# Decoder layer: decayed linear attention, retention cross-attention, shared and routed experts

A Trainium2 kernel in Tile, and a series of changes to it. Each change is traced through the code, then its result is given.

The kernel traces much of its work as Python generators (`attn`, `split`, `keys`, `gates`, `xattn`, `route` and others), and `run(gens, ORDER)` steps them in the sequence that `ORDER` spells. In `attn`, TensorE forms the projections into PSUM tiles of tag `mm`, using high and low F32R parts of `x` and the weights for every product not listed in `PLAIN`; ScalarE and VectorE apply the feature map, VectorE runs the decayed scans, and `xs` and `xt` are then updated in place. Routing, the shared expert and the 64 routed experts follow; expert weights are loaded into numbered tags of `ringb` and `ringc`, and token rows are gathered by indirect DMA. Dependences between accesses to a tile are tracked in traced order, and those not already covered become semaphore waits, except between two TensorE instructions, which get queue order only. A tile takes a slot of its tag at its first write, and the slot returns when its last access is done.

## The inputs

The reference program's inputs, by name, type and shape:

~~~text
x: float32 [4, 256, 256]
ctx_2048: float32 [4, 256, 256]
L0_attn_w_qkv: float32 [256, 768]
L0_attn_w_out: float32 [256, 256]
L0_attn_decay_param: float32 [16]
L0_xattn_Wh: float32 [2, 128, 128]
L0_xattn_wg_w: float32 [256, 256]
L0_xattn_wo_w: float32 [256, 256]
L0_xattn_gn_gamma: float32 [256]
L0_xattn_gn_beta: float32 [256]
L0_ffn_gate_w: float32 [64, 256]
L0_ffn_w_gate_up: float32 [64, 352, 256]
L0_ffn_w_down: float32 [64, 256, 176]
L0_ffn_ws_gate_up: float32 [704, 256]
L0_ffn_ws_down: float32 [256, 352]
~~~

## The kernel

This version passes the check below. Parts that the changes do not touch are left out, as marked.

~~~python
from contextlib import ExitStack
import concourse.bass as bass
import concourse.tile as tile
from concourse import mybir
from concourse.masks import make_identity
from concourse._compat import with_exitstack
F32 = mybir.dt.float32
F16 = mybir.dt.float16
F32R = mybir.dt.float32r
I32 = mybir.dt.int32
AF = mybir.ActivationFunctionType
ALU = mybir.AluOpType
AX = mybir.AxisListType
PSUM = bass.MemoryType.PSUM
DRAM = bass.MemoryType.DRAM
B, T, H = 4, 256, 256
NT = B * T
NQ = NT // 128
NE, TOPK, FF = 64, 6, 176
F0 = 112
FR = FF - F0
SFF = 352
XW = H + NE
NACC = 2
KO = 4
KH = 2 * KO
NRA = 0
NWARM = 40
NRB, NR = 14, 16
PACE = 65
AH = 6
LT, LG, LD = 3, 2, 1
NL = 3
XB = 3
GBE = ("a", "a")
PLAIN = {(0, 1)}
RESPE = False
ADDW = (lambda nc: nc.gpsimd, lambda nc: nc.gpsimd)
POWX, ACTA, ACTB = True, (0,1), (0,1)
ORDER = "00057163220k10a2021d31c230211b03a31A2d3b1c23C3sDsBwywyxwxxkzyzzwxwxryrzyrzRPhrhRXRRVvRhrhSHSeHeHHSEEQSS"
BIG = 3.0e38
@with_exitstack
def tile_decoder(ctx: ExitStack, tc: tile.TileContext, xtok, xT, ctxT, wqkv, wout, dec, wh, whT, wg, wo,
                 gb, gateT, wgu, wd0, wd1, wsgu, wsd, dn, cst, hsel, out):
    nc = tc.nc
    pers = ctx.enter_context(tc.tile_pool(name="pers", bufs=1))
    ringa = ctx.enter_context(tc.tile_pool(name="ringa", bufs=1))
    small = ctx.enter_context(tc.tile_pool(name="small", bufs=2))
    rt = ctx.enter_context(tc.tile_pool(name="rt", bufs=1))
    mm = ctx.enter_context(tc.tile_pool(name="mm", bufs=4, space=PSUM))
    tr = ctx.enter_context(tc.tile_pool(name="tr", bufs=2, space=PSUM))
    yp = ctx.enter_context(tc.tile_pool(name="yp", bufs=2, space=PSUM))
    dram = ctx.enter_context(tc.tile_pool(name="dram", bufs=1, space=DRAM))
    t1s = ExitStack()
    t1 = t1s.enter_context(tc.tile_pool(name="t1", bufs=1))
    work = t1s.enter_context(tc.tile_pool(name="work", bufs=3))
    def load(src, shape, name, pool=None, eng=None):
        t = (pool or pers).tile(shape, F32, name=name)
        (eng or nc.sync).dma_start(t, src)
        return t
    nc.scalar.preload_act_table_set("natural_log_exp_and_others")
    xs = pers.tile([128, NQ, H], F32, name="xs")
    xt = pers.tile([128, 2, NT], F32, name="xt")
    wqkv_s = t1.tile([128, 2, 3 * H], F32, name="wqkv_s")
    ctxT_s = t1.tile([128, 2, NT], F32, name="ctxT_s")
    dec_s = load(dec, [128, 2], "dec_s", small, nc.scalar)
    whT_s = load(whT, [128, 2, 128], "whT_s", t1, nc.scalar)
    hsel_s = load(hsel, [128, 2, 16], "hsel_s", t1, nc.scalar)
    for k in range(2):
        nc.sync.dma_start(xt[:, k, 0:T], xT[:, k, 0:T])
        nc.sync.dma_start(wqkv_s[:, k, H:2 * H], wqkv[:, k, H:2 * H])
    for i in (0, 2):
        nc.sync.dma_start(wqkv_s[:, :, i * H:(i + 1) * H], wqkv[:, :, i * H:(i + 1) * H])
    for b in range(1, B):
        nc.sync.dma_start(xt[:, :, b * T:b * T + T], xT[:, :, b * T:b * T + T])
    wout_s = load(wout, [128, 2, H], "wout_s", t1)
    for b in range(B):
        cs = slice(b * T, b * T + T)
        nc.sync.dma_start(xs.rearrange("p (s b) h -> p s b h", s=2)[:, :, b, :],
                          xtok.rearrange("p (s b) h -> p s b h", s=2)[:, :, b, :])
        nc.sync.dma_start(ctxT_s[:, :, cs], ctxT[:, :, cs])
        if b == 0:
            wh_s = load(wh, [128, 2, 128], "wh_s", t1)
    wg_s = load(wg, [128, 2, H], "wg_s", t1)
    dn_s = load(dn, [128, 2, 384], "dn_s", t1)
    gb_s = load(gb, [128, 2, 2], "gb_s", t1)
    wo_s = load(wo, [128, 2, H], "wo_s", t1)
    gateT_s = load(gateT, [128, 2, NE], "gateT_s", rt)
    cst_s = load(cst, [128, cst.shape[1]], "cst_s", rt)
    tmp_pools = ExitStack()
    pool = {"shw": tmp_pools.enter_context(tc.tile_pool(name="shw", bufs=1, side="right"))}
    wsgu_s = load(wsgu, [128, 2, 2 * SFF], "wsgu_s", pool["shw"])
    wsd_s = load(wsd, [128, 3, H], "wsd_s", pool["shw"])
    zero = rt.tile([128, XW], F32, name="zero")
    nc.gpsimd.memset(zero, 0.0)
    xtab = dram.tile([NT + 128, XW], F32, name="xtab")
    nc.sync.dma_start(xtab[NT:NT + 128, :], zero)
    accs = []
    for i in range(NACC):
        acc = dram.tile([NT + 128, H], F32, name=f"acc{i}")
        if i:
            nc.sync.dma_start(acc[0:NT, :].rearrange("(p a) h -> p a h", p=128),
                                zero[:, None, 0:H].to_broadcast([128, NT // 128, H]))
        nc.sync.dma_start(acc[NT:NT + 128, :], zero[:, 0:H])
        accs.append(acc)
    rings, place = [ringa], {}
    def expert_tiles(j):
        place[j] = n = j if j < NR else place[(j - NR) * PACE // (NE + KH - 1 - NR)]
        pool = rings[(n >= NRA) + (n >= NRA + NRB)]
        g = pool.tile([128, 2, 2 * FF], F32, name="wgu_t", tag=f"wgu{n}")
        a = pool.tile([F0, H], F32, name="wd0_t", tag=f"wda{n}")
        r = pool.tile([FR, H], F32, name="wd1_t", tag=f"wdb{n}")
        return g, a, r
    def load_expert(e, tiles):
        g, a, r = tiles
        if isinstance(e, int):
            e = bass.ds(e, 1)
        else:
            e = bass.ds(e, 1)
        nc.sync.dma_start(g, wgu[e].rearrange("o p k f -> p (o k) f"))
        nc.sync.dma_start(a, wd0[e].rearrange("o p f -> p (o f)"))
        nc.sync.dma_start(r, wd1[e].rearrange("o p f -> p (o f)"))
        return tiles
    ident = pers.tile([128, 128], F32, name="ident")
    ones_h = rt.tile([128, 128], F16, name="ones_h")
    nc.vector.memset(ones_h, 1.0)
    make_identity(nc, ident)
    AT = t1.tile([128, 2, 2, T], F32, name="AT")
    nc.gpsimd.memset(AT[:, :, 1, 0:128], 1.0)
    dcy = small.tile([128, 2], F32, name="dcy", bufs=1)
    nc.scalar.activation(dcy, dec_s, AF.Exp, scale=-1.0)
    nc.vector.tensor_scalar(dcy, dcy, 1.0, None, ALU.add)
    nc.vector.reciprocal(dcy, dcy)
    dct = t1.tile([128, 2, T], F32, name="dct")
    nc.gpsimd.memset(dct, 1.0)
    for c in range(2):
        nc.vector.tensor_scalar(dct[:, c, :], dct[:, c, :], dcy[:, c:c + 1], None, ALU.mult)
        nc.vector.memset(dct[:, c, 0:1], 0.0)
    co = [0]
    def cslice(n):
        s = cst_s[:, co[0]:co[0] + n]
        co[0] += n
        return s
    def half(src, shape, name):
        t = rt.tile(shape, F16, name=name)
        nc.gpsimd.tensor_copy(t, src)
        return t
    tri_h = half(cslice(128), [128, 128], "tri_h")
# ... lines 149 to 158 left out
    for e in (1e-5, 1e-3):
        eps_t[e] = pers.tile([128, 1], F32, name=f"eps{len(eps_t)}")
        nc.gpsimd.memset(eps_t[e], e)
    nhalf = pers.tile([128, 8], F32, name="nhalf")
    nc.gpsimd.memset(nhalf, -0.5)
    def rsqrt(var, n, eps):
        v = small.tile([128, n], F32, name="rs_v")
        y = small.tile([128, n], F32, name="rs_y")
        t = small.tile([128, n], F32, name="rs_t")
        nc.scalar.activation(y, var, AF.Ln, bias=eps_t[eps])
        nc.scalar.activation(y, y, AF.Exp, scale=-0.5)
        nc.vector.tensor_scalar(v, var, eps, -0.5, ALU.add, ALU.mult)
        nc.vector.tensor_tensor(t, y, y, ALU.mult)
        nc.vector.tensor_tensor(t, t, v, ALU.mult)
        nc.vector.scalar_tensor_tensor(y, t, 1.5, y, ALU.add, ALU.mult)
        return y
    def rs_power(mv, eps):
        v, ng, r, nm = (small.tile([128, 2], F32, name=f"rp_{k}", bufs=4) for k in ("v", "g", "r", "n"))
        nc.vector.tensor_scalar(v, mv[:, :, 1], eps, None, ALU.add)
        nc.vector.tensor_scalar(ng, mv[:, :, 0], -1.0, None, ALU.mult)
        nc.gpsimd.tensor_tensor(r, v, nhalf[:, 0:2], ALU.pow)
        nc.gpsimd.tensor_tensor(nm, ng, r, ALU.mult)
        return r, nm
    def stats(srcs):
        mv = small.tile([128, len(srcs), 2], F32, name="ln_mv", tag="ln_mv", bufs=4)
        for i, s in enumerate(srcs):
            st = small.tile([128, 6], F32, name="ln_st", tag="ln_st", bufs=4)
            nc.vector.bn_stats(st, s)
            nc.vector.bn_aggr(mv[:, i, :], st)
        return mv
    def normalise(dsts, srcs, mv, eps, act, by=None):
        r, nm = by or (rsqrt(mv[:, :, 1], len(srcs), eps), None)
        if act and nm is None:
            nm = small.tile([128, len(srcs)], F32, name="ln_nm", tag="ln_nm")
            nc.vector.scalar_tensor_tensor(nm, mv[:, :, 0], -1.0, r, ALU.mult, ALU.mult)
        for i, (d, s) in enumerate(zip(dsts, srcs)):
            if i in act:
                nc.scalar.activation(d, s, AF.Identity, bias=nm[:, i:i + 1], scale=r[:, i:i + 1])
            else:
                nc.vector.tensor_scalar(d, s, mv[:, i, 0:1], r[:, i:i + 1], ALU.subtract, ALU.mult)
    KT = t1.tile([128, 2, NT], F32, name="KT")
    V = t1.tile([128, 2, 2, B, 128], F32, name="V")
    W = t1.tile([128, 2, 2, B, T], F32, name="W")
    ps = tr.tile([128, 128], F32, name="ps_warm", tag="tr")
    for _ in range(NWARM):
        nc.tensor.matmul(ps, ones_h, ones_h, start=True, stop=True)
    gm2 = t1.tile([128, 2, 128], F32, name="gm2")
    ps = tr.tile([128, 2, 128], F32, name="ps_wh", tag="tr")
# ... lines 207 to 209 left out
    def flat(t):
        return t.rearrange("p c t -> p (c t)")
    wsgu_h = pool["shw"].tile([128, 2, 2 * SFF], F32R, name="wsgu_h")
    wsd_h = pool["shw"].tile([128, 3, H], F32R, name="wsd_h")
    wsgu_l = pool["shw"].tile([128, 2, 2 * SFF], F32R, name="wsgu_l")
    wsd_l = pool["shw"].tile([128, 3, H], F32R, name="wsd_l")
    def shared_weights():
        for w, hi, lo in ((wsgu_s, wsgu_h, wsgu_l), (wsd_s, wsd_h, wsd_l)):
            nc.scalar.copy(hi, w)
            nc.gpsimd.tensor_tensor(lo, w, hi, ALU.subtract)
            yield
    sps = [yp.tile([128, 384], F32, name=f"ps_s{h}", tag="yp") for h in range(2)]
    wq_h = t1.tile([128, 2, 3 * H], F32R, name="wq_h")
    wq_l = t1.tile([128, 2, 3 * H], F32R, name="wq_l")
    xparts = {}
    def split_x(b, eng):
        xparts[b] = hi, lo = [work.tile([128, 2, T], F32R, name=f"x_{k}", tag=f"x_{k}", bufs=XB) for k in "hl"]
        src = xt[:, :, b * T:b * T + T]
        nc.scalar.copy(hi, src)
        eng.tensor_tensor(lo, src, hi, ALU.subtract)
    def split(b):
        split_x(b, nc.gpsimd)
        yield
    def split_w(i, eng):
        o = slice(i * H, i * H + H)
        nc.scalar.copy(wq_h[:, :, o], wqkv_s[:, :, o])
        eng.tensor_tensor(wq_l[:, :, o], wqkv_s[:, :, o], wq_h[:, :, o], ALU.subtract)
    def attn(b):
        cs = slice(b * T, b * T + T)
        blk = [slice(b * T + st * 128, b * T + st * 128 + 128) for st in range(2)]
        def qkv(i):
            ps = mm.tile([128, 2, T], F32, name="ps_qkv", tag="mm")
            xh, xl = xparts.get(b, (None, None))
            pairs = [(wqkv_s, xt[:, :, cs])] if (b, i) in PLAIN else [(wq_h, xh), (wq_l, xh), (wq_h, xl)]
            for c in range(2):
                for n, (w, x_) in enumerate(pairs):
                    for k in range(2):
                        nc.tensor.matmul(ps[:, c, :], w[:, k, i * H + c * 128:i * H + c * 128 + 128], x_[:, k, :],
                                         start=(n == k == 0), stop=(n == len(pairs) - 1 and k == 1))
            return ps
        def phi(ps, i):
            f = work.tile([128, 2, T], F32, name="f_t", tag=f"f{i}")
            e = work.tile([128, 2, T], F32, name="e_t", tag="e_t")
            r = work.tile([128, 2, T], F32, name="r_t", tag="r_t")
            nc.scalar.activation(e, ps, AF.Exp)
            nc.scalar.activation(r, ps, AF.Relu)
            nc.vector.scalar_tensor_tensor(f, e, 1.0, r, ALU.min, ALU.add)
            return f
        kf = phi(qkv(1), 1)
        if b == 0:
            split_x(0, nc.vector)
            for i in (0, 2, 1):
                split_w(i, nc.vector)
        yield
        qf = phi(qkv(0), 0)
        ks = work.tile([128, 2, T], F32, name="ks", tag="ks")
        nc.vector.tensor_tensor_scan(flat(ks), flat(dct), flat(kf), 0.0, ALU.mult, ALU.add)
        nc.gpsimd.tensor_tensor(ks, qf, ks, ALU.mult)
        yield
        kvs = work.tile([128, 2, T], F32, name="kvs", tag="kvs")
        nc.vector.tensor_tensor(kf, kf, qkv(2), ALU.mult)
        nc.vector.tensor_tensor_scan(flat(kvs), flat(dct), flat(kf), 0.0, ALU.mult, ALU.add)
        nc.gpsimd.tensor_tensor(kvs, qf, kvs, ALU.mult)
        yield
        ps = tr.tile([128, 2, 16], F32, name="ps_den", tag="tr")
# ... lines 275 to 278 left out
        rec = small.tile([128, 2, 16], F32, name="rec")
        nc.vector.tensor_scalar(rec, ps, 1e-6, None, ALU.max)
        nc.vector.reciprocal(rec, rec)
        rx = work.tile([128, 2, 2, 128], F32, name="rx")
# ... lines 283 to 285 left out
        ps = tr.tile([128, 2, T], F32, name="ps_rec", tag="tr")
# ... lines 287 to 290 left out
        yield
        xb = [xs[:, st * 4 + b, :] for st in range(2)]
        ps = mm.tile([128, 2, H], F32, name="ps_o", tag="mm")
        for st in range(2):
            for c in range(2):
                nc.tensor.matmul(ps[:, st, :], kvs[:, c, st * 128:st * 128 + 128], wout_s[:, c, :],
                                 start=(c == 0), stop=(c == 1))
            nc.vector.tensor_tensor(xb[st], ps[:, st, :], xb[st], ALU.add)
        normalise(xb, xb, stats(xb), 1e-5, (0,))
        yield
        ps = tr.tile([128, 2, T], F32, name="ps_x1t", tag="tr")
        for k in range(2):
            for st in range(2):
                nc.tensor.transpose(ps[:, k, st * 128:st * 128 + 128], xb[st][:, k * 128:(k + 1) * 128], ident)
        nc.scalar.copy(xt[:, :, cs], ps)
        yield
        for h in range(2):
            for tt in range(2):
                o, s0 = (0, 0) if tt == 0 else (256, 128)
                nc.tensor.matmul(sps[h][:, o:o + T - s0], KT[:, h, blk[tt]], xt[:, h, b * T + s0:b * T + T],
                                 start=(b == 0 and tt == 0), stop=(b == B - 1 and tt == 1))
        yield
    def keys(b):
        cs = slice(b * T, b * T + T)
        ps = mm.tile([128, 2, T], F32, name="ps_k", tag="mm")
        for h in range(2):
            nc.tensor.matmul(ps[:, h, :], gm2[:, h, :], ctxT_s[:, h, cs], start=True, stop=True)
        nc.scalar.copy(KT[:, :, cs], ps)
        yield
        ps = mm.tile([128, 2, 2, 128], F32, name="ps_v", tag="mm")
# ... lines 321 to 325 left out
    def gates(b):
        cs = slice(b * T, b * T + T)
        ps = mm.tile([128, 2, T], F32, name="ps_w", tag="mm")
        for m in range(2):
            for k in range(2):
                nc.tensor.matmul(ps[:, m, :], wg_s[:, k, m * 128:(m + 1) * 128], xt[:, k, cs],
                                 start=(k == 0), stop=(k == 1))
        w = work.tile([128, 2, T], F32, name="w_t", tag="e_t")
        nc.scalar.activation(w, ps, AF.Relu)
        for m in range(2):
            for i, eng in enumerate(GBE):
                if eng == "a":
                    nc.scalar.activation(W[:, i, m, b, :], w[:, m, :], AF.Copy, scale=gb_s[:, m, i:i + 1])
                else:
                    getattr(nc, eng).tensor_scalar(W[:, i, m, b, :], w[:, m, :], gb_s[:, m, i:i + 1], None, ALU.mult)
        yield
    def run(gens, order):
        for c in order:
            next(gens[c], None)
    M_h = pers.tile([128, NQ, NE], F16, name="M_h")
    wtab = pers.tile([128, NQ, NE], F32, name="wtab")
    hots = []
    def weights_of_keys():
        for h in range(2):
            ab = work.tile([128, 512], F32, name="ab", tag="ks")
            nc.scalar.activation(ab[:, 0:384], sps[h], AF.Abs)
            for tt in range(2):
                o, s0 = (0, 0) if tt == 0 else (256, 128)
                n = T - s0
                nc.vector.tensor_tensor(AT[:, h, tt, s0:T], ab[:, o:o + n], dn_s[:, h, o:o + n], ALU.mult)
                nc.vector.tensor_scalar(AT[:, h, tt, s0:T], AT[:, h, tt, s0:T], 1.0, None, ALU.max)
            yield
    def xattn(st, i):
        q0 = st * 4 + 2 * i
        ps = mm.tile([128, 2, H], F32, name="ps_ov", tag="mm")
# ... lines 361 to 367 left out
        n_t = work.tile([128, 2, H], F32, name="n_t")
        mv = stats(ob)
        normalise([n_t[:, b, :] for b in range(2)], ob, mv, 1e-3, ACTA, rs_power(mv, 1e-3) if POWX else None)
        yield
        ps = tr.tile([128, 2, 2, 128], F32, name="ps_nt", tag="tr")
# ... lines 373 to 375 left out
        y = work.tile([128, 2, 2, 128], F32, name="y_t", tag="r_t")
# ... lines 377 to 380 left out
        yield
        xq = xs[:, q0:q0 + 2, :]
        xb = [xs[:, q0 + b, :] for b in range(2)]
        ps = yp.tile([128, 2, H], F32, name="ps_wo", tag="yp")
        if RESPE:
            nc.tensor.matmul(ps, ident, xq, start=True, stop=False)
        for b in range(2):
            for m in range(2):
                nc.tensor.matmul(ps[:, b, :], y[:, m, b, :], wo_s[:, m, :], start=(m == 0 and not RESPE),
                                 stop=(b == m == 1 if RESPE else m == 1))
        zb = [ps[:, b, :] for b in range(2)] if RESPE else xb
        if not RESPE:
            nc.vector.tensor_tensor(xq, ps, xq, ALU.add)
        mv = stats(zb)
        normalise(xb, zb, mv, 1e-5, ACTB, rs_power(mv, 1e-5) if POWX else None)
        yield
        ps = tr.tile([128, 2, 2, 128], F32, name="ps_x2t", tag="tr")
        for k in range(2):
            for b in range(2):
                nc.tensor.transpose(ps[:, k, b, :], xb[b][:, k * 128:(k + 1) * 128], ident)
        nc.scalar.copy(xt[:, :, q0 * 128:q0 * 128 + 256].rearrange("p k (b s) -> p k b s", b=2), ps)
        yield
    ha, hb, ab, ex, zs, lgs, nmx = {}, {}, {}, {}, {}, {}, {}
    def quad(st):
        return slice(st * 4, st * 4 + 4)
    def route(st):
        qs = quad(st)
        ps = mm.tile([128, 4, NE], F32, name="ps_l", tag="mm")
        for i in range(4):
            for k in range(2):
                nc.tensor.matmul(ps[:, i, :], xt[:, k, st * 512 + i * 128:st * 512 + i * 128 + 128],
                                 gateT_s[:, k, :], start=(k == 0), stop=(k == 1))
        lgs[st] = lg = pool["shw"].tile([128, 4, NE], F32, name="lg", bufs=2)
        nc.scalar.copy(lg, ps)
        nc.scalar.dma_start(xtab[st * 512:st * 512 + 512, 0:H].rearrange("(q p) h -> p q h", p=128), xs[:, qs, :])
        yield
        t8 = small.tile([128, 4, 8], F32, name="t8")
        nmx[st] = small.tile([128, 4], F32, name="nmx")
        mr = pool["shw"].tile([128, 4, NE], F32, name="mr")
# ... lines 420 to 428 left out
        pc = mm.tile([128, 4, NE], F32, name="ps_c", tag="mm")
# ... lines 430 to 437 left out
        z = pool["shw"].tile([128, 4, NE], F32, name="z_t")
        a_h = rt.tile([128, 4, NE], F16, name=f"a_h{st}")
        b_h = pool["shw"].tile([128, 4, NE], F16, name="b_h")
# ... lines 441 to 445 left out
        hb[st] = pool["hot"].tile([128, 4, 16, NE], F16, name=f"hotB{st}")
# ... lines 447 to 449 left out
        ha[st] = pool["hot"].tile([128, 4, 4, 16, 16], F16, name=f"hotA{st}")
        levels(st, 0, 8)
        yield
    def levels(st, lo, hi):
        for v in range(lo, hi):
            nc.vector.scalar_tensor_tensor(ha[st].rearrange("p q g v e -> p (q g) v e")[:, :, v, :],
                                           ab[st].rearrange("p q (g e) -> p (q g) e", g=4), float(v),
                                           vtx[:, quad(st), :].rearrange("p q (g e) -> p (q g) e", g=4),
                                           ALU.is_equal, ALU.mult)
    def exps():
        for st in range(2):
            ex[st] = pool["sh"].tile([128, 4, NE], F32, name="ex", bufs=2)
            zs[st] = small.tile([128, 4], F32, name="zs")
            for i in range(4):
                nc.scalar.activation(ex[st][:, i, :], lgs[st][:, i, :], AF.Exp, bias=nmx[st][:, i:i + 1],
                                     accum_out=zs[st][:, i:i + 1])
        yield
    def gate_weights(st):
        qs = quad(st)
        sm = small.tile([128, 4], F32, name="sm")
        nc.gpsimd.tensor_tensor(ex[st], ex[st], M_h[:, qs, :], ALU.mult)
        nc.vector.tensor_reduce(sm, ex[st], AX.X, ALU.add)
        nc.vector.scalar_tensor_tensor(sm, zs[st], 1e-20, sm, ALU.mult, ALU.add)
        nc.vector.reciprocal(sm, sm)
        nc.vector.tensor_tensor(wtab[:, qs, :], ex[st], sm[:, :, None].to_broadcast([128, 4, NE]), ALU.mult)
        nc.scalar.dma_start(xtab[st * 512:st * 512 + 512, H:XW].rearrange("(q p) h -> p q h", p=128),
                            wtab[:, qs, :])
        yield
    sact = {0: [], 1: []}
    def shared_up(st):
        cs = slice(st * 512, st * 512 + 512)
        xh = pool["sh"].tile([128, 2, 512], F32R, name="xh", tag="xh")
        xl = pool["sh"].tile([128, 2, 512], F32R, name="xl", tag="xl")
        nc.scalar.copy(xh, xt[:, :, cs])
        nc.gpsimd.tensor_tensor(xl, xt[:, :, cs], xh, ALU.subtract)
        yield
        for f in range(3):
            n = 128 if f < 2 else SFF - 256
            pu = mm.tile([128, 512], F32, name="ps_su", tag="mm")
            pg = mm.tile([128, 512], F32, name="ps_sg", tag="mm")
            for p_, o in ((pg, 0), (pu, SFF)):
                for i, (w, x_) in enumerate(((wsgu_h, xh), (wsgu_l, xh), (wsgu_h, xl))):
                    for k in range(2):
                        nc.tensor.matmul(p_[0:n, :], w[:, k, o + f * 128:o + f * 128 + n], x_[:, k, :],
                                         start=(i == k == 0), stop=(i == 2 and k == 1))
            t = pool["sh"].tile([128, 512], F32, name="sh_t", tag="sh_t", bufs=2)
            th = pool["sh"].tile([128, 512], F32R, name="sh_h", tag="sh_h", bufs=3)
            tl = pool["sh"].tile([128, 512], F32R, name="sh_l", bufs=3)
            nc.scalar.activation(t[0:n], pg[0:n, :], AF.Silu)
            nc.vector.tensor_tensor(t[0:n], t[0:n], pu[0:n, :], ALU.mult)
            nc.scalar.copy(th[0:n], t[0:n])
            nc.gpsimd.tensor_tensor(tl[0:n], t[0:n], th[0:n], ALU.subtract)
            sact[st].append((th, tl, n))
            yield
    def shared_down(st):
        for i in range(2):
            ps = yp.tile([128, 2, H], F32, name="ps_sd", tag="yp")
            for q in (2 * i, 2 * i + 1):
                tok_ = slice(q * 128, q * 128 + 128)
                for f, (th, tl, n) in enumerate(sact[st]):
                    for j, (t, w) in enumerate(((th, wsd_h), (th, wsd_l), (tl, wsd_h))):
                        nc.tensor.matmul(ps[:, q % 2, :], t[0:n, tok_], w[0:n, f, :],
                                         start=(f == j == 0), stop=(f == j == 2))
            q0 = st * 4 + 2 * i
            nc.vector.tensor_tensor(xs[:, q0:q0 + 2, :], xs[:, q0:q0 + 2, :], ps, ALU.add)
            nc.scalar.dma_start(accs[0][q0 * 128:q0 * 128 + 256, :].rearrange("(q p) h -> p q h", p=128),
                                xs[:, q0:q0 + 2, :])
            yield
    idxs = pers.tile([128, NE], I32, name="idxs")
    idxo = pers.tile([128, KO], I32, name="idxo")
    def slots(lv, g):
        ps = mm.tile([128, 16, 16], F32, name="ps_g", tag="mm")
# ... lines 522 to 525 left out
        gm = pool["p2"].tile([128, 16, 16], F32, name="gm", bufs=2)
        nc.vector.tensor_tensor(gm, ps, msk1.rearrange("p (b e) -> p b e", b=16), ALU.mult)
        rb = small.tile([128, 16], F32, name="rb")
        nc.vector.tensor_reduce(rb, gm, AX.X, ALU.add)
        xx = small.tile([128, 8, 16], F16, name="xx", bufs=4)
# ... lines 531 to 533 left out
    def finish(src, dst, n):
        tmp = small.tile([128, 16], F32, name="ix_t")
        nc.vector.tensor_scalar(tmp[:, 0:n], src, 0.0, pcol, ALU.is_equal, ALU.mult)
        nc.vector.scalar_tensor_tensor(dst, src, float(NT), tmp[:, 0:n], ALU.add, ALU.add)
    gat, tok, act, ahead, ysp = {}, {}, {}, {}, []
    def gather(j):
        xg = pool["xg"].tile([128, XW], F32, name="xg")
        ix = idxs[:, j:j + 1] if j < NE else idxo[:, j - NE:j - NE + 1]
        nc.gpsimd.indirect_dma_start(out=xg, out_offset=None, in_=xtab,
                                     in_offset=bass.IndirectOffsetOnAxis(ap=ix, axis=0))
        gat[j] = xg, ix
    def tables():
        for g in range(4):
            xx = slots(0, g)
            ps = yp.tile([128, 16], F32, name="ps_ix", tag="yp")
            nc.tensor.matmul(ps, xx, sel16_h, start=True, stop=True)
            finish(ps, idxs[:, g * 16:(g + 1) * 16], 16)
            yield
        for j in range(AH):
            gather(j)
        yield
    def pools():
        t1s.close()
        pool["sh"] = tmp_pools.enter_context(tc.tile_pool(name="sh", bufs=1, side="right", reuse_waits="tile"))
        pool["p2"] = ctx.enter_context(tc.tile_pool(name="p2", bufs=1, reuse_waits="tile"))
        pool["xg"] = ctx.enter_context(tc.tile_pool(name="xg", bufs=AH + 1, reuse_waits="tile"))
        pool["hot"] = ctx.enter_context(tc.tile_pool(name="hot", bufs=1, reuse_waits="tile"))
        rings.append(ctx.enter_context(tc.tile_pool(name="ringb", bufs=1, reuse_waits="tile")))
        for j in range(NRA, NRA + NRB):
            ahead[j] = load_expert(j, expert_tiles(j))
        yield
    def more_ring():
        tmp_pools.close()
        pool["mw"] = ctx.enter_context(tc.tile_pool(name="mw", bufs=3, side="right", reuse_waits="tile"))
        rings.append(ctx.enter_context(tc.tile_pool(name="ringc", bufs=1, side="right", reuse_waits="tile")))
        for j in range(NRA + NRB, NR):
            ahead[j] = load_expert(j, expert_tiles(j))
        yield
# ... lines 572 to 581 left out
    for j in range(NRA):
        ahead[j] = load_expert(j, expert_tiles(j))
    run(gens, ORDER)
    p2, mw = pool["p2"], pool["mw"]
    ntile = NE + KO
    oh = pers.tile([128, KH, NE], F32, name="oh")
    eidi = pers.tile([128, KH], I32, name="eidi")
    hd = pers.tile([128, NE], F32, name="hd")
    fli = pers.tile([128, 1], I32, name="fli")
    put = []
    def beyond():
        pn = mm.tile([128, NE], F32, name="ps_n", tag="mm")
        for q in range(NQ):
            nc.tensor.matmul(pn, ones_h, M_h[:, q, :], start=(q == 0), stop=(q == NQ - 1))
        cnt = small.tile([128, NE], F32, name="cnt", bufs=1)
        nc.vector.tensor_copy(cnt, pn)
        ov = small.tile([128, 2, NE], F32, name="ov", bufs=1)
        for i in range(2):
            nc.vector.tensor_scalar(ov[:, i, :], cnt, 128.0 + 64 * i, None, ALU.is_gt)
        one64 = small.tile([128, NE], F32, name="one64", bufs=1)
        nc.vector.memset(one64, 1.0)
        yield
        nh = small.tile([128, NE], F32, name="nh", bufs=1)
        rk = small.tile([128, 2, NE], F32, name="rk", bufs=1)
# ... lines 606 to 611 left out
        oh1 = p2.tile([128, KH, NE], F32, name="oh1", tag="eid")
        for i, o in enumerate((oh, oh1)):
            nc.vector.tensor_tensor(o, rk[:, i:i + 1, :].to_broadcast([128, KH, NE]),
                                    iotaj[:, :, None].to_broadcast([128, KH, NE]), ALU.is_equal)
# ... lines 616 to 618 left out
        eid = p2.tile([128, KH, NE], F32, name="eid", tag="eid")
        nc.vector.tensor_tensor(eid, oh, iotae[:, None, :].to_broadcast([128, KH, NE]), ALU.mult)
        eidr = small.tile([128, KH], F32, name="eidr", bufs=1)
# ... lines 622 to 624 left out
        left = small.tile([128, NE], F32, name="left", bufs=1)
# ... lines 626 to 628 left out
        flr = small.tile([128, 1], F32, name="flr", bufs=1)
# ... lines 630 to 636 left out
        for g in range(4):
            xx = slots(1, g)
            tq = small.tile([128, 2, NE], F32, name="tq")
            rg = small.tile([128, 2], F32, name="rg")
            nc.vector.tensor_tensor(tq, gsel[:, None, g * NE:(g + 1) * NE].to_broadcast([128, 2, NE]), rk, ALU.mult)
            nc.vector.tensor_reduce(rg, tq, AX.X, ALU.add)
            sj = small.tile([128, 2, KH], F16, name="sj", bufs=4)
# ... lines 644 to 647 left out
        po = yp.tile([128, KO], F32, name="ps_io", tag="yp")
        for u in range(2):
            for g, (xx, sj) in enumerate(xxs):
                for i in range(2):
                    nc.tensor.matmul(po[u * 64:u * 64 + 64, :], xx[:, i * 4:i * 4 + 4, :], sj[:, i, u, :],
                                     start=(g == i == 0), stop=(g == 3 and i == 1))
        finish(po, idxo, KO)
        yield
        last = pers.tile([128, NL], F32, name="last")
        nc.vector.tensor_copy(last, idxo[:, KO - NL:KO])
        tid = pool["hot"].tile([128, NT], I32, name="tid", tag="hotB1")
        nc.gpsimd.iota(tid, pattern=[[1, NT]], base=0, channel_multiplier=0)
        for i in range(NL):
            if i % 2 == 0:
                pt = pool["hot"].tile([128, 2, NT], F32R, name="put", tag=("hotA0", "hotB0")[i // 2])
# ... lines 663 to 667 left out
    def halves(src, name, bufs, eng):
        hi, lo = (mw.tile(list(src.shape), F32R, name=name + k, tag=name + k, bufs=bufs) for k in "hl")
        if eng is nc.scalar:
            eng.copy(hi, src)
        else:
            eng.tensor_copy(hi, src)
        nc.vector.tensor_tensor(lo, src, hi, ALU.subtract)
        return hi, lo
    def weights(j):
        if j < NE:
            return [ahead.pop(j) if j in ahead else load_expert(j, expert_tiles(j))]
        ws = []
        for h in (2 * (j - NE), 2 * (j - NE) + 1):
            ev = nc.sync.value_load(eidi[0:1, h:h + 1], min_val=0, max_val=NE - 1)
            ws.append(load_expert(ev, expert_tiles(NE + h)))
        return ws
    def gate_up(ws, xk, pool=mm, tag="mm"):
        pg = pool.tile([128, 3, 128], F32, name="ps_gu", tag=tag)
        sA = mw.tile([128, 128], F32, name="sA", tag="sA", bufs=LG + 2)
        sC = mw.tile([128, 128], F32, name="sC", tag="sC", bufs=LG + 2)
# ... lines 688 to 697 left out
    def shares(ws):
        n = 128 // len(ws)
        return [(h, slice(h * n, h * n + n)) for h in range(len(ws))]
    def down_split(parts):
        py = yp.tile([128, H], F32, name="ps_y", tag="yp")
        n = len(parts)
        for i, ((sh_, sl), (wh_, wl), k) in enumerate(parts):
            nc.tensor.matmul(py, sh_[0:k], wh_[0:k], start=(i == 0), stop=False)
            nc.tensor.matmul(py, sh_[0:k], wl[0:k], start=False, stop=False)
            nc.tensor.matmul(py, sl[0:k], wh_[0:k], start=False, stop=(i == n - 1))
        return py
    def down(ws, sA, sC):
        py = yp.tile([128, H], F32, name="ps_y", tag="yp")
        for h, t in shares(ws):
            _, a, r = ws[h]
            nc.tensor.matmul(py[t, :], sC[0:FR, t], r, start=True, stop=False)
            nc.tensor.matmul(py[t, :], sA[0:F0, t], a, start=False, stop=True)
        return py
    def tokens(j, xg):
        pt = tr.tile([128, 2, 128], F32, name="ps_xt", tag="tr")
        for k in range(2):
            nc.tensor.transpose(pt[:, k, :], xg[:, k * 128:(k + 1) * 128], ident)
        xk = mw.tile([128, 2, 128], F32, name="xk", tag="xk")
        nc.scalar.copy(xk, pt)
        if j >= NE:
            wt = small.tile([128, 1], F32, name="w_o")
            tq = small.tile([128, NE], F32, name="tq2")
# ... lines 725 to 727 left out
            nc.vector.tensor_reduce(wt, tq, AX.X, ALU.add)
        else:
            wt = xg[:, H + j:H + j + 1]
        return xk, wt
    sums = []
    def place_rows(t):
        if not sums:
            sums.extend(mm.tile([128, 2, H], F32, name="ps_z", tag="mm") for _ in range(4))
        for i in range(4):
            for q in range(2):
                for k in range(2):
                    nc.tensor.matmul(sums[i][:, q, :], put[t][:, (2 * i + q) * 128:(2 * i + q) * 128 + 128],
                                     ysp[t][:, k, :], start=(t == q == k == 0), stop=(i == 0 and t == NL - 1 and q == k == 1))
    for i in range(-LT, ntile):
        if i == NE:
# ... lines 743 to 751 left out
        if i == ntile - NL:
            y1 = pool["hot"].tile([128, NQ, H], F32, name="y1", tag="hotA1")
# ... lines 754 to 771 left out
        if i + NL < ntile:
            ys = mw.tile([128, H], F32, name="ys", tag="ys", bufs=4)
# ... lines 774 to 777 left out
        else:
            if not ysp:
                ysps = pool["hot"].tile([128, NL, 2, H], F32R, name="ysp", tag="hotB1")
# ... lines 781 to 786 left out
    def add_sums(src, stop):
        for i in range(1, 4):
            nc.tensor.matmul(sums[i], ident, src[:, 2 * i:2 * i + 2, :], start=False, stop=stop)
    place_rows(NL - 1)
    with tc.If(more > 0):
        nc.gpsimd.memset(xs, 0.0)
        rest = p2.tile([128, NQ, NE], F32, name="rest", tag="eid")
        for st in range(2):
            pc = tr.tile([128, 4, NE], F32, name="ps_fc", tag="tr")
# ... lines 796 to 807 left out
        with tc.For_i(0, NE, 1) as ev:
            ws = [load_expert(ev, expert_tiles(0))]
            rc = small.tile([128, NQ], F32, name="rc")
# ... lines 811 to 821 left out
    def measure(i):
        mvs[i] = mv = stats(zs[i])
        rs[i] = rs_power(mv, 1e-5)
# ... lines 825 to 830 left out
_INS = ["xtok", "xT", "ctxT", "wqkv", "wout", "dec", "wh", "whT", "wg", "wo", "gb", "gateT", "wgu", "wd0", "wd1",
        "wsgu", "wsd", "dn", "cst", "hsel"]
def _layout(inputs):
# ... lines 834 to 837 left out
    def kp(w):
        return w.reshape(w.shape[0] // 128, 128, w.shape[1]).transpose(1, 0, 2)
# ... lines 840 to 865 left out
    D = np.where(expo[None] <= 0, gam[:, None, None] ** expo[None], 0.0).astype(f)
    Dn = D / np.sqrt(D.sum(-1, dtype=f))[:, None, :] / np.sqrt(f(128))
    DT = Dn.transpose(2, 0, 1)
# ... lines 869 to 882 left out
def kernel(**inputs):
# ... lines 884 to 887 left out
    for name, a in _layout(inputs).items():
        arrays[f"in_{name}_dram"] = a
        args.append(nc.dram_tensor(f"in_{name}_dram", a.shape, mybir.dt.from_np(a.dtype), kind="ExternalInput").ap())
    o = nc.dram_tensor("out_0_dram", (128, NQ, H), F32, kind="ExternalOutput").ap()
# ... lines 892 to 897 left out
~~~

## The check

Each version is built for the chip and then run in the instruction-level simulator with its race detector on. The run must end, and the outputs must be finite and agree with the reference within bounds. A version can fail by a data race (a PSUM bank conflict among them), a semaphore race, a deadlock, NaN or inf, wrong values, a read of memory that it has not written, or a refusal by the build. The simulator fills memory that was never written with NaN and refuses most reads of bytes that still belong to an earlier tile. Tile gives a tile its slot at its first write; tiles of one tag take their slots in the order in which the code first writes them, while other ready work may be reordered; a deadlock over slots is found when the kernel is built.

## Change 1, to the kernel above

This one passes the check and is taken as given; a later change starts from it.

~~~diff
--- before.py
+++ after.py
@@ -26,7 +26,7 @@
 KH = 2 * KO
 NRA = 0
 NWARM = 40
-NRB, NR = 14, 16
+NRB, NR = 13, 16
 PACE = 65
 AH = 6
 LT, LG, LD = 3, 2, 1
@@ -37,7 +37,7 @@
 RESPE = False
 ADDW = (lambda nc: nc.gpsimd, lambda nc: nc.gpsimd)
 POWX, ACTA, ACTB = True, (0,1), (0,1)
-ORDER = "00057163220k10a2021d31c230211b03a31A2d3b1c23C3sDsBwywyxwxxkzyzzwxwxryrzyrzRPhrhRXRRVvRhrhSHSeHeHHSEEQSS"
+ORDER = "000517a3602102012123132bb1230c30dAk123B1c2ad33CssDwwxxywzzyxzywxzwxryryzrPhHRRrkRhRrXRvhVSheeSSSHHHEEQS"
 BIG = 3.0e38
 @with_exitstack
 def tile_decoder(ctx: ExitStack, tc: tile.TileContext, xtok, xT, ctxT, wqkv, wout, dec, wh, whT, wg, wo,
~~~

## Change 2, to the kernel above

~~~diff
--- before.py
+++ after.py
@@ -26,7 +26,7 @@
 KH = 2 * KO
 NRA = 0
 NWARM = 40
-NRB, NR = 14, 16
+NRB, NR = 13, 16
 PACE = 65
 AH = 6
 LT, LG, LD = 3, 2, 1
@@ -81,6 +81,9 @@
         nc.sync.dma_start(ctxT_s[:, :, cs], ctxT[:, :, cs])
         if b == 0:
             wh_s = load(wh, [128, 2, 128], "wh_s", t1)
+            wout_s = load(wout, [128, 2, H], "wout_s", t1)
+        nc.sync.dma_start(xs.rearrange("p (s b) h -> p s b h", s=2)[:, :, b, :],
+                          xtok.rearrange("p (s b) h -> p s b h", s=2)[:, :, b, :])
     wg_s = load(wg, [128, 2, H], "wg_s", t1)
     dn_s = load(dn, [128, 2, 384], "dn_s", t1)
     gb_s = load(gb, [128, 2, 2], "gb_s", t1)
@@ -223,7 +226,7 @@
     wq_l = t1.tile([128, 2, 3 * H], F32R, name="wq_l")
     xparts = {}
     def split_x(b, eng):
-        xparts[b] = hi, lo = [work.tile([128, 2, T], F32R, name=f"x_{k}", tag=f"x_{k}", bufs=XB) for k in "hl"]
+        xparts[b] = hi, lo = [work.tile([128, 2, T], F32R, name=f"x_{k}", tag=f"x_{k}", bufs=2) for k in "hl"]
         src = xt[:, :, b * T:b * T + T]
         nc.scalar.copy(hi, src)
         eng.tensor_tensor(lo, src, hi, ALU.subtract)
@@ -255,6 +258,8 @@
             nc.scalar.activation(r, ps, AF.Relu)
             nc.vector.scalar_tensor_tensor(f, e, 1.0, r, ALU.min, ALU.add)
             return f
+        if b and b not in xparts:
+            split_x(b, nc.gpsimd)
         kf = phi(qkv(1), 1)
         if b == 0:
             split_x(0, nc.vector)
~~~

The change moves one expert set to `ringc`, repeats the loads of `wout_s` and `xs`, cuts tags `x_h` and `x_l` to two slots, and adds a conditional `split_x` in `attn`. Two things are to be checked: whether each repeated load is ordered before the compute on its buffer, and whether the fourth `x_h`/`x_l` pair's slots free without needing later `ps_qkv` tiles of tag `mm`.

`load` makes a tile named `wout_s` in `t1`, whose `bufs=1` gives that tag one slot. The first tile's only access is its own DMA, so the slot returns after it, and the second tile is the one `attn` reads. The repeated `xs` writes are traced before `run(gens, ORDER)`, so every use of `xs` waits for them. This place holds.

`ORDER` opens `00057163220k10a2021d31c23`: `0` to `3` step `attn`, and `5`, `7`, `6`, which occur once each as `split` yields once, step `split` for batches 1, 3, 2 (`gens` is among the lines left out). The `xparts` entry of each of batches 1, 3 and 2 exists before its batch's first step, and `if b` leaves out batch 0, so the added `split_x` in `attn` never runs. `x_h` is written for batches 0, 1, 3, 2. Steps `000` finish batch 0, whose slot goes to batch 3. Batches 1 and 3 hold both slots until their third steps, at `21` and `c23`.

The `ps_qkv` tiles of those steps follow batch 2's pair at `22` in tag `mm`, so `22` must be first written earlier. Its matmuls read the `xh` that `6` writes. `6` waits for batch 1 or 3, they wait for `22`, and `22` waits for `6`.

Verdict: it deadlocks.

Result: the version deadlocked.

~~~text
DeadlockException: Deadlock detected!
Tile x_h_331 (needed by I-333, InstTensorCopy from kernel.py::231) is waiting for a slot of tag 'x_h' (without tag= or offset=, a tile's tag is its name) of pool 'work' (bufs=2); all of that tag's slots are held by x_h_304, x_h_308.
If the tiles on a line above must be live at the same time, raise bufs= for their tag or give some of them another tag.
  line 897, in kernel: with tile.TileContext(nc) as tc:
~~~

## Change 3, to the kernel above

~~~diff
--- before.py
+++ after.py
@@ -239,13 +239,10 @@
         blk = [slice(b * T + st * 128, b * T + st * 128 + 128) for st in range(2)]
         def qkv(i):
             ps = mm.tile([128, 2, T], F32, name="ps_qkv", tag="mm")
-            xh, xl = xparts.get(b, (None, None))
-            pairs = [(wqkv_s, xt[:, :, cs])] if (b, i) in PLAIN else [(wq_h, xh), (wq_l, xh), (wq_h, xl)]
             for c in range(2):
-                for n, (w, x_) in enumerate(pairs):
-                    for k in range(2):
-                        nc.tensor.matmul(ps[:, c, :], w[:, k, i * H + c * 128:i * H + c * 128 + 128], x_[:, k, :],
-                                         start=(n == k == 0), stop=(n == len(pairs) - 1 and k == 1))
+                for k in range(2):
+                    nc.tensor.matmul(ps[:, c, :], wqkv_s[:, k, i * H + c * 128:i * H + c * 128 + 128],
+                                     xt[:, k, cs], start=(k == 0), stop=(k == 1))
             return ps
         def phi(ps, i):
             f = work.tile([128, 2, T], F32, name="f_t", tag=f"f{i}")
@@ -256,10 +253,6 @@
             nc.vector.scalar_tensor_tensor(f, e, 1.0, r, ALU.min, ALU.add)
             return f
         kf = phi(qkv(1), 1)
-        if b == 0:
-            split_x(0, nc.vector)
-            for i in (0, 2, 1):
-                split_w(i, nc.vector)
         yield
         qf = phi(qkv(0), 0)
         ks = work.tile([128, 2, T], F32, name="ks", tag="ks")
~~~

The change computes every `qkv` product directly from `wqkv_s` and `xt` in F32 and drops the splits of the weights and batch 0. Two things are to be checked: whether all `qkv` matmuls of a batch read its `xt` columns before `ps_x1t` is copied over them, and whether the unwritten `wq_h` and `wq_l` and the `x_h` and `x_l` that no matmul reads leave allocation and release sound.

For batch `b`, each `qkv` call issues four matmuls that read `xt[:, k, cs]`, and `cs` covers that batch's 256 columns only. The first line that overwrites those columns is `nc.scalar.copy(xt[:, :, cs], ps)`, three or more yields later in the same generator. Its `ps_x1t` transposes `xb`, which came from `ps_o`, which multiplied `kvs`; `kvs` is built from `qf`, `kf` and `qkv(2)`. All three products are therefore complete before the copy has its input. In PSUM each tile is one 2 KiB bank, and the `c = 0` group ends before the `c = 1` group starts, so its data is final by then.

`wq_h` and `wq_l` now have no write, and a tile takes a slot only at its first write, so they hold no slot and nothing waits for them. `split_x` runs only through `split`, for batches 1, 2 and 3: three pairs for `XB = 3` slots. `x_h` is last read by the subtraction and `x_l` is only written there, so both are released after that instruction, well before `t1s.close()`. No `ps_qkv` tile depends on a split any more.

Verdict: it passes the check.

Result: the version passed the check.

## Change 4, to the kernel above

~~~diff
--- before.py
+++ after.py
@@ -223,7 +223,7 @@
     wq_l = t1.tile([128, 2, 3 * H], F32R, name="wq_l")
     xparts = {}
     def split_x(b, eng):
-        xparts[b] = hi, lo = [work.tile([128, 2, T], F32R, name=f"x_{k}", tag=f"x_{k}", bufs=XB) for k in "hl"]
+        xparts[b] = hi, lo = [work.tile([128, 2, T], F32R, name=f"x_{k}", tag=f"x_{k}", bufs=2) for k in "hl"]
         src = xt[:, :, b * T:b * T + T]
         nc.scalar.copy(hi, src)
         eng.tensor_tensor(lo, src, hi, ALU.subtract)
~~~

The change gives the tags `x_h` and `x_l` two slots each in place of `XB`, which is three. Two things are to be checked: whether the batch that holds the slot wanted by the fourth `split_x` can finish its `qkv` matmuls without waiting behind `ps_qkv` tiles of tag `mm` that need that split, and whether batch 0's pair is fully read before the third split's first write.

`ORDER` opens `00057163220k10a2021d31c23`, where `0` to `3` step `attn` and `5`, `7`, `6`, which occur once each as `split` yields once, step `split` for batches 1, 3, 2 (`gens` is among the lines left out). The fourth pair is the one that `6` writes, and the two slots are then held by batches 1 and 3. For batches 1 to 3, `attn` reads its pair in `qkv(1)`, `qkv(0)` and `qkv(2)`, one call per step, so batch 1 lets go at its third step, `21`, and batch 3 at `c23`. Batch 2's first two steps, `22`, stand before both.

All `ps_qkv` tiles share tag `mm` and are first written in code order. Those of `22` start with a matmul that reads batch 2's `xh`. Thus `6` waits for a slot of batch 1 or 3; their remaining `ps_qkv` tiles wait for `22` to be first written; `22` waits for `6`. The circle is closed, although `mm` has four slots.

Batch 0's pair is read only in `000`, whose three `ps_qkv` tiles fit in `mm`. It is free for the third split, `7`, so the fourth is the first to stall.

Verdict: it deadlocks.

Result: the version deadlocked.

~~~text
DeadlockException: Deadlock detected!
Tile x_h_325 (needed by I-327, InstTensorCopy from kernel.py::228) is waiting for a slot of tag 'x_h' (without tag= or offset=, a tile's tag is its name) of pool 'work' (bufs=2); all of that tag's slots are held by x_h_298, x_h_302.
If the tiles on a line above must be live at the same time, raise bufs= for their tag or give some of them another tag.
  line 892, in kernel: with tile.TileContext(nc) as tc:
~~~

## Change 5, to the kernel above

~~~diff
--- before.py
+++ after.py
@@ -81,6 +81,9 @@
         nc.sync.dma_start(ctxT_s[:, :, cs], ctxT[:, :, cs])
         if b == 0:
             wh_s = load(wh, [128, 2, 128], "wh_s", t1)
+            wout_s = load(wout, [128, 2, H], "wout_s", t1)
+        nc.sync.dma_start(xs.rearrange("p (s b) h -> p s b h", s=2)[:, :, b, :],
+                          xtok.rearrange("p (s b) h -> p s b h", s=2)[:, :, b, :])
     wg_s = load(wg, [128, 2, H], "wg_s", t1)
     dn_s = load(dn, [128, 2, 384], "dn_s", t1)
     gb_s = load(gb, [128, 2, 2], "gb_s", t1)
~~~

The change loads `wout_s` a second time under the same name and repeats the `xs` load of every batch inside the loop. Two things are to be checked: whether the second `wout_s` tile can take the single slot in `t1` from the first and is the one `attn` reads, and whether each repeated `xs` write lands before `attn` updates those rows in place.

`load` names the tile `wout_s`, so both calls use one tag of `t1`, and `bufs=1` gives it one slot. Between the two calls stand only loads of `xs`, `ctxT_s` and `wh_s`, so the first tile's sole access is its own DMA. When that completes the slot returns, and the second DMA takes it; nothing it needs waits for it. `attn` looks up `wout_s` when it is stepped, after the name has been bound to the second tile, so its matmuls read bytes of the living tile.

Each batch's rows `st * 4 + b` of `xs` are now written by two DMAs with the same source. The Trainium skill, "DMA: Bandwidth & Descriptors", says that sharing a queue does not order them and that a completion semaphore does; the tracked write-after-write dependence supplies that wait. The whole `for b in range(B)` loop is traced before `run(gens, ORDER)`, so the in-place `nc.vector.tensor_tensor(xb[st], ps[:, st, :], xb[st], ALU.add)` follows the second write of its rows, and no load can undo the update.

Verdict: it passes the check.

Result: the version passed the check.

## Change 6, on top of change 1

~~~diff
--- before.py
+++ after.py
@@ -37,7 +37,7 @@
 RESPE = False
 ADDW = (lambda nc: nc.gpsimd, lambda nc: nc.gpsimd)
 POWX, ACTA, ACTB = True, (0,1), (0,1)
-ORDER = "000517a3602102012123132bb1230c30dAk123B1c2ad33CssDwwxxywzzyxzywxzwxryryzrPhHRRrkRhRrXRvhVSheeSSSHHHEEQS"
+ORDER = "00057163220k10a2021d31c230211b03a31A2d3b1c23C3sDsBwywyxwxxkzyzzwxwxryrzyrzRPhrhRXRRVvRhrhSHSeHeHHSEEQSS"
 BIG = 3.0e38
 @with_exitstack
 def tile_decoder(ctx: ExitStack, tc: tile.TileContext, xtok, xT, ctxT, wqkv, wout, dec, wh, whT, wg, wo,
~~~

The change puts back the original `ORDER` while `NRB` stays at 13, so the first kernel's step sequence runs with 13 expert sets in `ringb` and three in `ringc`. Two things are to be checked: whether `mw` and the three sets of `ringc` fit on the right side once `tmp_pools` closes, and whether `expert_tiles` and `ahead` map every expert to a ring that exists when it loads.

One expert set takes 2816 bytes a partition for `wgu_t` and 1024 each for `wd0_t` and `wd1_t`, 4864 in all; `ringc` holds three, 14592 bytes. `more_ring` calls `tmp_pools.close()` before it opens `mw` and `ringc`, which gives back `shw` and `sh`; the shared weights with their high and low copies alone are 26112 bytes. `ORDER` sets no pool's size. Against the first kernel, which fits with `NRB` at 14, one set of 4864 bytes leaves the left side and the same 4864 reach the right, so the two sides together need no more.

With `NRA = 0`, `rings[(n >= NRA) + (n >= NRA + NRB)]` gives index 1 for sets 0 to 12 and index 2 for 13 to 15. `pools` appends `ringb` before loading the former, `more_ring` appends `ringc` before loading the latter, and `ahead` has all sixteen before `weights` pops any. For `j` from 16 to 71, `(j - 16) * 65 // 55` runs from 0 to 65, is always below `j` and never repeats. Each later expert takes over the slots of one earlier expert, from which no other expert takes over directly, and `NRB` is not in that formula.

Verdict: it passes the check.

Result: the version passed the check.
